# A change to a kernel

A Trainium2 kernel in raw Bass. Each change is traced through the code before it is run; then its result is given, and at the end why.

## The inputs

The reference program's inputs, by name, type and shape:

~~~text
x: float32 [4, 256, 256]
ctx_1024: float32 [4, 256, 128]
L0_xattn_in_proj_w: float32 [256, 128]
L0_xattn_conv_w: float32 [256, 4]
L0_xattn_conv_b: float32 [256]
L0_xattn_x_proj_w: float32 [40, 256]
L0_xattn_dt_proj_w: float32 [256, 8]
L0_xattn_dt_proj_b: float32 [256]
L0_xattn_A_log: float32 [256, 16]
L0_xattn_D: float32 [256]
L0_ffn_w_gate: float32 [1024, 256]
L0_ffn_w_up: float32 [1024, 256]
L0_ffn_w_down: float32 [256, 1024]
L1_xattn_in_proj_w: float32 [256, 128]
L1_xattn_conv_w: float32 [256, 1, 4]
L1_xattn_conv_b: float32 [256]
L1_xattn_x_proj_w: float32 [40, 256]
L1_xattn_dt_proj_w: float32 [256, 8]
L1_xattn_dt_proj_b: float32 [256]
L1_xattn_A_log: float32 [256, 16]
L1_xattn_D: float32 [256]
L1_ffn_gate_w: float32 [256, 8]
L1_ffn_w1: float32 [8, 256, 176]
L1_ffn_w3: float32 [8, 256, 176]
L1_ffn_w2: float32 [8, 176, 256]
~~~

## The kernel

This version passes the check below. Parts that the changes do not touch are left out, as marked.

~~~python
import numpy as np
import concourse.bass as bass
from concourse import mybir
from contextlib import ExitStack
P = 128
B, L, DX = 4, 256, 256
TOK = B * L
CH = 512
NB = CH // L
NCH = TOK // CH
TT = CH // P
DM, DI, DS, DR, DC = 128, 256, 16, 8, 4
HV = DI // P
EB = P // DS
# ... lines 15 to 20 left out
NE, EI = 8, 176
MOE = NE * EI
EPS = 1e-5
NPART = 3
PADW = DC - 1 + L
LEAD = 4
NDA, NHB = 5, 9
SUMLAG = 7
def tiles_of(p):
    return HID // P if p < NCH else MOE // P
def first_tile(p):
    return sum(tiles_of(i) for i in range(p))
def schedule():
    at = {}
    def put(slot, *step):
# ... lines 36 to 87 stand in the diff
def bank_uses():
    uses = []
# ... lines 90 to 107 stand in the diff
USE = bank_uses()
def build(nc, x, ctx_t, in_proj_t, channel, x_proj_t, dt_proj_t, a_log, w_gate_t, w_up_t, w_down_t,
          route_w, w1_t, w3_t, w2_t, sel_spread, sel_sum, perm, ident, sel_weight, small, out):
    f32, bf16, u32 = mybir.dt.float32, mybir.dt.bfloat16, mybir.dt.uint32
    ALU, ACT = mybir.AluOpType, mybir.ActivationFunctionType
    ctx = ExitStack()
    with ctx:
        def sb(name, shape, dt=f32):
            return ctx.enter_context(nc.sbuf_tensor(name, shape, dt))
        def sem(name):
            return ctx.enter_context(nc.semaphore(name))
        xs = sb("xs", [P, TOK // P, DX])
        ctxt = sb("ctxt", [P, TOK])
        inp = sb("inp", [P, 2, HV, P])
        chan = sb("chan", [P, 2, HV, 7])
        xpr = sb("xpr", [P, 2, HV, DR + 2 * DS])
# ... lines 124 to 129 left out
        hid = sb("hid", [P, MOE // P, CH])
        sels32 = hid[0:NPART * 32, 4, :].rearrange("p (j n) -> p j n", j=4)
        selw32 = hid[0:NPART * NE, 0:3, :].rearrange("p a n -> p (a n)")[:, 0:MOE]
# ... lines 133 to 135 left out
        sml = sb("sml", [P, NE + TT])
        sels = sb("sels", [NPART * 32, 4, P], bf16)
        selw = sb("selw", [NPART * NE, MOE], bf16)
        aneg = sb("aneg", [P, 2, BP])
        xbc = sb("xbc", [P, 2, HV, 2, EB, DS])
        dperm = sb("dperm", [P, 2, HV, P])
        xpad = sb("xpad", [P, HV, NB, PADW])
        conv = sb("conv", [P, HV, NB, L])
        u = sb("u", [P, 2, HV, CH])
        brep = sb("brep", [P, 2, CH])
# ... lines 146 to 155 stand in the diff
        hst = sb("hst", [P, NHB, CH])
        sz = sb("sz", [P, HV, CH])
        bns = [sb(f"bns{i}", [P, TT, 6]) for i in range(2)]
        mv = [sb(f"mv{i}", [P, TT, 2]) for i in range(2)]
        ve = [sb(f"ve{i}", [P, TT]) for i in range(2)]
        rstd = [sb(f"rstd{i}", [P, TT]) for i in range(2)]
        shift = sb("shift", [P, TT])
        xn = sb("xn", [P, TT, DX])
        xnt = sb("xnt", [P, KX, CH])
        th = sb("th", [P, 2, CH])
        lg = sb("lg", [P, TT, NE])
        top = sb("top", [P, TT, NE])
        tix = sb("tix", [P, TT, NE], u32)
# ... lines 169 to 176 left out
        wtok = sb("wtok", [P, TT, NE])
        whb = sb("whb", [P, TT, NPART, NE], bf16)
        wr = sb("wr", [P, TT, 2, NE])
        wprt = sb("wprt", [P, TT, NPART, NE])
        wts = sb("wts", [NPART * NE, CH], bf16)
        def bank(name):
            return ctx.enter_context(nc.psum_tensor(name, [P, CH], f32))
# ... lines 184 to 186 left out
        gen = [bank(f"gen{i}") for i in range(3)]
        in_ctx, in_sel, in_x, in_ffn, in_moe, in_w = (sem(n) for n in (
            "in_ctx", "in_sel", "in_x", "in_ffn", "in_moe", "in_w"))
        consts_made, a_exp, a_made = sem("consts_made"), sem("a_exp"), sem("a_made")
# ... lines 191 to 207 stand in the diff
        block = ctx.enter_context(nc.Block())
        NIN = {"ctx": 5, "sel": 4, "x": 1, "ffn": 3, "moe": 4}
        def full(eng, use):
            b, n = USE[use]
            eng.wait_ge(bank_full[b], n + 1)
            return gen[b]
        def free(ins, use):
            ins.then_inc(bank_read[USE[use][0]], 1)
        def wait_read(eng, use):
            b, n = USE[use]
            eng.wait_ge(bank_read[b], n + 1)
# ... lines 219 to 228 stand in the diff
            for k in range(NPART):
                for s in range(4):
                    sync.dma_start(stack[32 * k:32 * k + 32, h, :, s, :],
                                   parts[32 * s:32 * s + 32, k, :, h, :]).then_inc(stacked[h], 16)
        @block.sync
        def _(sync):
            sync.dma_start(ctxt[:], ctx_t).then_inc(in_ctx, 16)
            sync.dma_start(inp[:], in_proj_t).then_inc(in_ctx, 16)
            sync.dma_start(chan[:], channel).then_inc(in_ctx, 16)
            sync.dma_start(xpr[:], x_proj_t).then_inc(in_ctx, 16)
# ... lines 239 to 243 left out
            sync.dma_start(xs[:], x).then_inc(in_x, 16)
            sync.dma_start(idn[:], ident).then_inc(in_moe, 16)
            sync.dma_start(sml[:], small).then_inc(in_moe, 16)
            sync.dma_start(selw32, sel_weight).then_inc(in_moe, 16)
            sync.dma_start(rw[:], route_w).then_inc(in_moe, 16)
# ... lines 249 to 260 left out
            for c in range(NCH):
                for i in range(2):
                    p = NCH + c
                    wait_read(sync, ("down", p, i))
                    t = TT * c + 2 * i
                    sync.dma_start(out[:, t:t + 2, :], xs[:, t:t + 2, :]).then_inc(stored, 16)
            sync.wait_ge(stored, 16 * 2 * NCH)
        @block.tensor
        def _(pe):
            def claim(use):
                b, n = USE[use]
                if n >= 1:
                    pe.wait_ge(bank_read[b], n)
                return gen[b]
            def done(ins, use):
                ins.then_inc(bank_full[USE[use][0]], 1)
            def project(p):
                lay, c = divmod(p, NCH)
                if p == 0:
                    pe.wait_ge(in_ctx, 16 * NIN["ctx"])
                for h in range(HV):
# ... lines 282 to 300 stand in the diff
                for h in range(HV):
                    ps = claim(("project_dt", p, h))
                    done(nc.tensor.matmul(ps[:], dtp[:, lay, h, :], dtlo[:], start=True, stop=True),
                         ("project_dt", p, h))
            def spread(k, quantity, banks, ready):
# ... lines 306 to 308 left out
                if i == 0:
                    pe.wait_ge(stacked[h], 16 * 4 * NPART * (p + 1))
                nc.tensor.matmul(banks[k % 2][:], sels[:, j, :], stack[:, h, quantity, s, :],
                                 start=True, stop=True).then_inc(ready, 1)
# ... lines 313 to 320 left out
            def sum_batch(m):
# ... lines 322 to 324 left out
                if s == 0:
                    if half >= 1:
                        pe.wait_ge(y_gated, half)
                    if m == 0:
                        pe.wait_ge(consts_made, 2)
# ... lines 330 to 332 left out
                for j in range(4):
                    last = nc.tensor.matmul(yps[32 * j:32 * j + 32, :], sely[:, s, :], hst[:, (4 * m + j) % NHB, :],
                                            start=False, stop=(s == 3), skip_group_check=True)
                last.then_inc(y_summed, 1)
            def turn_y(p):
                if p == 0:
                    pe.wait_ge(in_moe, 16 * NIN["moe"])
                pe.wait_ge(y_gated, 2 * (p + 1))
                for i in range(2):
                    ps = claim(("turn_y", p, i))
                    for t in range(2):
                        for h in range(HV):
                            last = nc.tensor.transpose(ps[:, t * DX + h * P:t * DX + (h + 1) * P],
                                                       sz[:, h, (2 * i + t) * P:(2 * i + t + 1) * P], idn[:])
                    done(last, ("turn_y", p, i))
            def turn_x(p):
                pe.wait_ge(ffn_normed, p + 1)
                for k in range(KX):
                    ps = claim(("turn_x", p, k))
                    for t in range(TT):
                        last = nc.tensor.transpose(ps[:, t * P:(t + 1) * P], xn[:, t, k * P:(k + 1) * P], idn[:])
                    done(last, ("turn_x", p, k))
            def route(p):
                for k in range(KX):
                    wait_read(pe, ("turn_x", p, k))
                ps = claim(("route", p))
                for t in range(TT):
                    for k in range(KX):
                        last = nc.tensor.matmul(ps[:, t * NE:(t + 1) * NE], xnt[:, k, t * P:(t + 1) * P],
                                                rw[:, k, :], start=(k == 0), stop=(k == KX - 1))
                done(last, ("route", p))
            def turn_w(p):
                pe.wait_ge(weights_made, p - NCH + 1)
                ps = claim(("turn_w", p))
                for t in range(TT):
                    last = nc.tensor.transpose(ps[0:NPART * NE, t * P:(t + 1) * P],
                                               wprt[:, t].rearrange("p k e -> p (k e)"), idn[:])
                done(last, ("turn_w", p))
            def gate_or_up(p, t, which):
                if which == "gate" and t == 0:
                    for k in range(KX):
                        wait_read(pe, ("turn_x", p, k))
                    if p == 0:
                        pe.wait_ge(in_ffn, 16 * NIN["ffn"])
                    if p == NCH:
                        pe.wait_ge(in_w, 16 * 3)
                w = ((wg, wu) if p < NCH else (w1, w3))[which == "up"]
                ps = claim((which, p, t))
                for k in range(KX):
                    last = nc.tensor.matmul(ps[:], w[:, k, t * P:(t + 1) * P], xnt[:, k, :],
                                            start=(k == 0), stop=(k == KX - 1))
                done(last, (which, p, t))
            def weight(p, t):
                if t == 0:
                    wait_read(pe, ("turn_w", p))
                ps = claim(("weight", p, t))
                done(nc.tensor.matmul(ps[:], selw[:, t * P:(t + 1) * P], wts[:], start=True, stop=True),
                     ("weight", p, t))
            def down(p, t):
                n = tiles_of(p)
                i, o = divmod(t, 2)
                if o == 0:
                    ps = claim(("down", p, i))
                    wait_hidden(pe, first_tile(p) + n - 1)
                else:
                    ps = gen[USE[("down", p, i)][0]]
                for k in range(n):
                    last = nc.tensor.matmul(ps[:, o * DX:(o + 1) * DX], hid[:, k, t * P:(t + 1) * P],
                                            wc[:, k, :], start=(k == 0), stop=(k == n - 1))
                if o == 1:
                    done(last, ("down", p, i))
            for slot in SLOTS:
# ... lines 405 to 408 left out
                m, r = divmod(slot - SUMLAG, 4)
                if r == 0 and 0 <= m < NBLK // 4:
                    sum_batch(m)
                for kind, p, *at in AT.get(slot, []):
# ... lines 413 to 419 stand in the diff
                        turn_y(p)
                    elif kind == "turn_x":
                        turn_x(p)
                    elif kind == "route":
                        route(p)
                    elif kind == "turn_w":
                        turn_w(p)
                    elif kind == "gate":
# ... lines 428 to 435 stand in the diff
        def _(act):
            steps = [0]
            def then(ins):
                steps[0] += 1
                ins.then_inc(act_step, 1)
                act.wait_ge(act_step, steps[0])
            def pad(p):
                if p == 0:
                    act.wait_ge(zeroed, 1)
# ... lines 445 to 451 stand in the diff
            def conv_silu(p):
                lay = p // NCH
# ... lines 454 to 495 stand in the diff
                    act.wait_ge(a_made, 1)
                    act.wait_ge(zeroed, 2)
                if k >= NDA:
                    act.wait_ge(scanned, k - NDA + 1)
                act.wait_ge(delta_spread, k + 1)
                nc.scalar.activation(da[:, k % NDA, :, 1:], dps[k % 2][:].rearrange("p (b l) -> p b l", b=NB)[:, :, 1:],
                                     ACT.Exp, scale=aneg[:, p // NCH, b:b + 1]).then_inc(decayed, 1)
            def gate_silu(p):
                act.wait_ge(gate_shift, p + 1)
                if p >= 1:
                    full(act, ("turn_y", p - 1, 1))
                for t in range(TT):
                    b, h = divmod(t, HV)
                    nc.scalar.activation(sz[:, h, b * L:(b + 1) * L], xs[:, TT * (p % NCH) + t, :], ACT.Silu,
                                         bias=shift[:, t:t + 1], scale=rstd[0][:, t:t + 1]).then_inc(gate_ready, 1)
            def keep_xt(p):
                for k in range(KX):
                    ps = full(act, ("turn_x", p, k))
                    ins = nc.scalar.activation(xnt[:, k, :], ps[:], ACT.Copy)
                    free(ins, ("turn_x", p, k))
            def tanh(p, t):
                n = first_tile(p) + t
                ps = full(act, ("gate", p, t))
                if n >= 2:
                    wait_hidden(act, n - 2)
                nc.scalar.activation(th[:, n % 2, :], ps[:], ACT.Tanh, scale=0.5).then_inc(tanh_ready, 1)
            act.wait_ge(in_sel, 16 * NIN["sel"])
            nc.scalar.activation(aneg[:], alog[:], ACT.Exp).then_inc(a_exp, 1)
            for slot in SLOTS:
                if 0 <= slot + LEAD < NBLK:
                    decay(slot + LEAD)
                for kind, p, *at in AT.get(slot, []):
                    if kind == "pad":
                        pad(p)
# ... lines 530 to 542 stand in the diff
                        keep_xt(p)
                    elif kind == "tanh":
                        tanh(p, at[0])
                    elif kind == "route_exp":
                        act.wait_ge(routed, p - NCH + 1)
                        nc.scalar.activation(e21[:], d21[:], ACT.Exp).then_inc(route_expd, 1)
                    elif kind == "keep_w":
                        ps = full(act, ("turn_w", p))
                        ins = nc.scalar.activation(wts[:], ps[0:NPART * NE, :], ACT.Copy)
                        free(ins, ("turn_w", p))
        @block.vector
        def _(dve):
            steps = [0]
            def then(ins):
# ... lines 557 to 596 stand in the diff
                if k % BP == 0:
                    wait_read(dve, ("project_bc", p, 0))
                nc.vector.tensor_tensor(ups[k % 2][:], ups[k % 2][:], brep[:, p % 2, :], ALU.mult)\
                    .then_inc(weighted, 1)
            def scan(k):
# ... lines 602 to 605 left out
                nc.vector.tensor_tensor_scan(hst[:, k % NHB, :], da[:, k % NDA].rearrange("p b l -> p (b l)"),
                                             ups[k % 2][:], 0.0, ALU.mult, ALU.add).then_inc(scanned, 1)
            def gate_y(half):
                p, h = divmod(half, HV)
# ... lines 610 to 629 stand in the diff
                                               op0=ALU.mult, op1=ALU.mult).then_inc(gate_shift, 1)
            def add_y(p):
                c = p % NCH
                for i in range(2):
                    ps = full(dve, ("turn_y", p, i))
                    t = TT * c + 2 * i
                    rows = xs[:, t:t + 2, :].rearrange("p a b -> p (a b)")
# ... lines 637 to 670 stand in the diff
                rows = xs[:, t:t + 2, :].rearrange("p a b -> p (a b)")
                ins = nc.vector.tensor_tensor(rows, ps[:], rows, ALU.add)
                free(ins, ("down", p, i))
            def top2(p):
                ps = full(dve, ("route", p))
                ins = nc.vector.tensor_copy(lg[:].rearrange("p t e -> p (t e)"), ps[:, 0:TT * NE])
# ... lines 677 to 684 stand in the diff
                dve.wait_ge(route_expd, p - NCH + 1)
                then(nc.vector.tensor_scalar(s21[:], e21[:], 1.0, None, ALU.add))
                then(nc.vector.reciprocal(p1[:], s21[:]))
                then(nc.vector.tensor_tensor(p2[:], e21[:], p1[:], ALU.mult))
                for t in range(TT):
                    nc.vector.tensor_scalar(m1[:, t, :], sml[:, 0:NE], tif[:, t, 0:1], p1[:, t:t + 1],
                                            ALU.is_equal, ALU.mult)
                    ins = nc.vector.tensor_scalar(m2[:, t, :], sml[:, 0:NE], tif[:, t, 1:2], p2[:, t:t + 1],
                                                  ALU.is_equal, ALU.mult)
                then(ins)
                then(nc.vector.tensor_tensor(wtok[:], m1[:], m2[:], ALU.add))
                left = wtok[:]
                for k in range(NPART):
                    then(nc.vector.tensor_copy(whb[:, :, k, :], left))
# ... lines 699 to 702 left out
            nc.vector.memset(xpad[:, :, :, 0:DC - 1], 0.0).then_inc(zeroed, 1)
# ... lines 704 to 711 left out
            ins.then_inc(consts_made, 1)
            dve.wait_ge(in_sel, 16 * NIN["sel"])
            nc.vector.tensor_copy(sels[:], sels32)
            for lay in range(2):
                for h in range(HV):
                    ins = nc.vector.tensor_scalar(dperm[:, lay, h, :], prm[:], chan[:, lay, h, 6:7], None, ALU.mult)
            ins.then_inc(consts_made, 1)
            dve.wait_ge(a_exp, 1)
            nc.vector.tensor_scalar(aneg[:], aneg[:], -1.0, None, ALU.mult).then_inc(a_made, 1)
            for slot in SLOTS:
# ... lines 722 to 726 left out
                if r == 0 and 0 <= half < NBLK // BH:
                    gate_y(half)
                if slot == 0:
# ... lines 730 to 745 stand in the diff
                        add_y(p)
                    elif kind == "ffn_norm":
                        ffn_norm(p)
                    elif kind == "top2":
# ... lines 750 to 757 stand in the diff
        def _(pool):
            def times_c(k):
                p = k // BP
                pool.wait_ge(scanned, k + 1)
                if k % BP == 0:
# ... lines 763 to 781 stand in the diff
    a = {k: np.ascontiguousarray(v) for k, v in inputs.items()}
    f = np.float32
    q = np.arange(P)
    chan_of_q = 32 * (q // 8 % 4) + 8 * (q // 32) + q % 8
    order = np.concatenate([h * P + chan_of_q for h in range(HV)])
    layers = ("L0_xattn_", "L1_xattn_")
    def stacked(name, lay_out):
        return np.stack([lay_out(a[n + name]) for n in layers])
    def rows(w):
        return w[order].reshape(HV, P, -1).transpose(1, 0, 2)
# ... lines 792 to 808 left out
        "route_w": k_tiles(a["L1_ffn_gate_w"]),
# ... lines 810 to 827 left out
~~~

## The check

Each version is built for the chip and then run in the instruction-level simulator with its race detector on. The run must end, and the outputs must be finite and agree with the reference within bounds. A version can fail by a data race, a semaphore race, a deadlock, NaN or inf, wrong values, a read of memory that it has not written, or a refusal by the build. The simulator fills memory that was never written with NaN and refuses most reads of bytes that still belong to an earlier tile.

## Change 1, to the kernel above

~~~diff
--- before.py
+++ after.py
@@ -36,52 +36,72 @@
         at.setdefault(slot, []).append(step)
     for p in range(NPASS):
         s = BP * (p - 1)
-        put(s + 0, "project", p)
-        put(s + 1, "pad", p)
-        put(s + 2, "conv", p, 0)
-        put(s + 3, "conv", p, 1)
-        put(s + 5, "conv_silu", p)
-        put(s + 6, "project_bc", p)
-        put(s + 7, "keep_bc", p)
-        put(s + 8, "project_dt", p)
-        put(s + 9, "dt_exp", p)
-        put(s + 10, "delta", p)
-        for q in range(2):
-            put(s + 11 + q, "hi", p, q)
-            put(s + 12 + q, "rest", p, q)
-            put(s + 13 + q, "mid", p, q)
-            put(s + 14 + q, "lo", p, q)
+        put(s - 12, "project", p)
+        put(s - 10, "pad", p)
+        for k in range(DC):
+            put(s - 8 + k, "tap", p, k)
+        put(s - 3, "conv_silu", p)
+        for i in range(3):
+            put(s - 1 + i, "project_bc", p, i)
+            put(s + 1 + i, "keep_bc", p, i)
+        put(s + 4, "project_dt", p)
+        put(s + 6, "dt_bias", p)
+        put(s + 7, "dt_abs", p)
+        put(s + 8, "dt_exp", p)
+        put(s + 9, "dt_ln", p)
+        put(s + 11, "round_up", p)
+        for h, k in ((0, s + 12), (1, s + 14)):
+            put(k, "lost", p, h)
+            put(k + 1 + h, "log_sum", p, h)
+            put(k + 2 + 2 * h, "delta", p, h)
+            put(k + 4 + 2 * h, "delta_u", p, h)
+        for (q, h), k in zip(((0, 0), (1, 0), (0, 1), (1, 1)), (s + 15, s + 17, s + 19, s + 21)):
+            put(k, "hi", p, q, h)
+            put(k + 2, "rest", p, q, h)
+            put(k + 3, "mid", p, q, h)
+            put(k + 5, "lo", p, q, h)
         s = BP * p
-        put(s + 3, "gate_stats", p)
-        put(s + 4, "gate_rstd", p)
-        put(s + 5, "gate_shift", p)
-        put(s + 6, "gate_silu", p)
+        put(s + 10, "gate_stats", p)
+        put(s + 11, "gate_aggr", p)
+        put(s + 12, "gate_rstd", p)
+        put(s + 14, "gate_shift", p)
+        put(s + 15, "gate_silu", p)
         s = BP * (p + 1)
-        put(s + 4, "turn_y", p)
-        put(s + 5, "add_y", p)
-        put(s + 6, "ffn_rstd", p)
-        put(s + 7, "ffn_norm", p)
-        put(s + 9, "turn_x", p)
-        put(s + 10, "keep_xt", p)
         moe = p >= NCH
-        if moe:
-            put(s + 11, "route", p)
-            put(s + 12, "top2", p)
-            put(s + 13, "route_exp", p)
-            put(s + 14, "route_w", p)
-            put(s + 15, "turn_w", p)
-            put(s + 16, "keep_w", p)
+        put(s + 7, "turn_y", p)
+        put(s + 8, "add_y", p)
+        put(s + 9, "ffn_stats", p)
+        put(s + 10, "ffn_aggr", p)
+        put(s + 11, "ffn_rstd", p)
+        put(s + 13, "ffn_norm", p)
+        put(s + 14, "turn_x", p)
+        put(s + 15, "keep_xt", p)
         n = tiles_of(p)
         for i in range(2 * n):
-            k = s + (16 + (i * 3) // 4 if moe else 11 + i)
+            k = s + 17 + i
             put(k, "gate" if i % 2 == 0 else "up", p, i // 2)
-            put(k + 1, "tanh" if i % 2 == 0 else "hidden", p, i // 2)
-        k = s + (32 if moe else 28)
+            if i % 2 == 0:
+                put(k + 1, "tanh", p, i // 2)
+                put(k + 1, "silu", p, i // 2)
+            else:
+                put(k + 1, "hidden", p, i // 2)
+        k = s + 17 + 2 * n + 1
+        if moe:
+            put(s + 17, "route", p)
+            put(s + 18, "top2", p)
+            put(s + 20, "route_exp", p)
+            put(s + 22, "route_w", p)
+            put(s + 24, "turn_w", p)
+            put(s + 25, "keep_w", p)
+            for t in range(n):
+                j = s + max(27 + t, 20 + 2 * t)
+                put(j, "weight", p, t)
+                put(j + 1, "weigh", p, t)
+            k = s + 20 + 2 * n
         for t in range(TT):
-            put(k + t, "down", p, t)
-        put(k + TT // 2, "add_down", p, 0)
-        put(k + TT, "add_down", p, 1)
-        put(k + TT, "store", p)
+            put(k + t + t // 2, "down", p, t)
+        put(k + 2, "add_down", p, 0)
+        put(k + 5, "add_down", p, 1)
     return at
 AT = schedule()
 SLOTS = range(min(AT), max(AT) + 1)
@@ -90,18 +110,10 @@
     for slot in SLOTS:
         for step in AT.get(slot, []):
             kind, p = step[0], step[1]
-            if kind in ("project", "project_dt"):
-                uses += [(kind, p, h) for h in range(HV)]
-            elif kind == "project_bc":
-                uses += [(kind, p, i) for i in range(3)]
-            elif kind in ("turn_y", "turn_x"):
-                uses += [(kind, p, h) for h in range(2)]
-            elif kind in ("route", "turn_w", "gate"):
+            if kind in ("project", "project_dt", "turn_y", "turn_x"):
+                uses += [(kind, p, i) for i in range(2)]
+            elif kind in ("project_bc", "route", "turn_w", "gate", "up", "weight"):
                 uses.append(step)
-            elif kind == "up":
-                uses.append(step)
-                if p >= NCH:
-                    uses.append(("weight",) + step[1:])
             elif kind == "down" and step[2] % 2 == 0:
                 uses.append(("down", p, step[2] // 2))
     return {u: (n % 3, n // 3) for n, u in enumerate(uses)}
@@ -146,10 +158,10 @@
         crep = sb("crep", [P, 2, CH])
         dtlo = sb("dtlo", [DR, CH])
         dtv = conv[:].rearrange("p h b l -> p (h b l)")
-        dta = sb("dta", [P, HV * CH])
         dtt = sb("dtt", [P, HV * CH])
         dtl = sb("dtl", [P, HV * CH])
-        val = sb("val", [P, 2, HV * CH])
+        dta = sb("dta", [P, HV * CH])
+        val = sb("val", [P, 2, HV, CH])
         parts = sb("parts", [P, NPART, 2, HV, CH], bf16)
         stack = sb("stack", [NPART * 32, HV, 2, 4, CH], bf16)
         da = sb("da", [P, NDA, NB, L])
@@ -191,17 +203,20 @@
         zeroed = sem("zeroed")
         bank_full = [sem(f"bank_full{i}") for i in range(3)]
         bank_read = [sem(f"bank_read{i}") for i in range(3)]
-        convolved, u_ready = sem("convolved"), sem("u_ready")
-        dt_ready, val_ready = sem("dt_ready"), sem("val_ready")
+        tapped, u_ready = sem("tapped"), sem("u_ready")
+        abs_ready, exp_ready, ln_ready, rounded, lost_ready, log_summed = (sem(n) for n in (
+            "abs_ready", "exp_ready", "ln_ready", "rounded", "lost_ready", "log_summed"))
+        delta_ready, delta_u_ready = sem("delta_ready"), sem("delta_u_ready")
         hi_ready, rest_ready, mid_ready, lo_ready = (sem(n) for n in (
             "hi_ready", "rest_ready", "mid_ready", "lo_ready"))
         stacked = [sem(f"stacked{h}") for h in range(HV)]
         delta_spread, decayed, u_spread, weighted, scanned, c_weighted, y_summed, y_gated = (sem(n) for n in (
             "delta_spread", "decayed", "u_spread", "weighted", "scanned", "c_weighted", "y_summed", "y_gated"))
-        gate_var, gate_rstd, gate_shift, gate_ready = (sem(n) for n in (
-            "gate_var", "gate_rstd", "gate_shift", "gate_ready"))
-        ffn_var, ffn_rstd, ffn_normed, tanh_ready = (sem(n) for n in (
-            "ffn_var", "ffn_rstd", "ffn_normed", "tanh_ready"))
+        stats_made, aggregated, var_ready, rstd_ready = (
+            [sem(f"{n}_{norm}") for norm in ("gate", "ffn")]
+            for n in ("stats_made", "aggregated", "var_ready", "rstd_ready"))
+        gate_shift, gate_ready, ffn_normed, tanh_ready = (sem(n) for n in (
+            "gate_shift", "gate_ready", "ffn_normed", "tanh_ready"))
         routed, route_expd, weights_made = (sem(n) for n in ("routed", "route_expd", "weights_made"))
         stored = sem("stored")
         act_step, dve_step, pool_step = sem("act_step"), sem("dve_step"), sem("pool_step")
@@ -219,10 +234,12 @@
         def wait_hidden(eng, n):
             p = max(i for i in range(NPASS) if first_tile(i) <= n)
             wait_read(eng, ("up" if p < NCH else "weight", p, n - first_tile(p)))
+        def order(p, q, h):
+            return 4 * p + 2 * h + q + 1
         def stack_parts(sync, p, h):
-            sync.wait_ge(hi_ready, 2 * (p + 1))
-            sync.wait_ge(mid_ready, 2 * (p + 1))
-            sync.wait_ge(lo_ready, 2 * (p + 1))
+            sync.wait_ge(hi_ready, order(p, 1, h))
+            sync.wait_ge(mid_ready, order(p, 1, h))
+            sync.wait_ge(lo_ready, order(p, 1, h))
             if p >= 1:
                 sync.wait_ge(delta_spread, BP * (p - 1) + BH * (h + 1))
                 sync.wait_ge(u_spread, BP * (p - 1) + BH * (h + 1))
@@ -282,19 +299,18 @@
                     ps = claim(("project", p, h))
                     done(nc.tensor.matmul(ps[:], inp[:, lay, h, :], ctxt[:, c * CH:(c + 1) * CH],
                                           start=True, stop=True), ("project", p, h))
-            def project_bc(p):
+            def project_bc(p, i):
                 lay = p // NCH
-                pe.wait_ge(u_ready, 2 * (p + 1))
-                if p == 0:
-                    pe.wait_ge(consts_made, 1)
-                for i in range(3):
-                    ps = claim(("project_bc", p, i))
-                    for h in range(HV):
-                        lhs = (xbc[:, lay, h, i].rearrange("p c n -> p (c n)") if i < 2
-                               else xpr[:, lay, h, 0:DR])
-                        o = ps[:] if i < 2 else ps[0:DR, :]
-                        last = nc.tensor.matmul(o, lhs, u[:, p % 2, h, :], start=(h == 0), stop=(h == HV - 1))
-                    done(last, ("project_bc", p, i))
+                if i == 0:
+                    pe.wait_ge(u_ready, 2 * (p + 1))
+                    if p == 0:
+                        pe.wait_ge(consts_made, 1)
+                ps = claim(("project_bc", p, i))
+                for h in range(HV):
+                    lhs = xbc[:, lay, h, i].rearrange("p c n -> p (c n)") if i < 2 else xpr[:, lay, h, 0:DR]
+                    o = ps[:] if i < 2 else ps[0:DR, :]
+                    last = nc.tensor.matmul(o, lhs, u[:, p % 2, h, :], start=(h == 0), stop=(h == HV - 1))
+                done(last, ("project_bc", p, i))
             def project_dt(p):
                 lay = p // NCH
                 wait_read(pe, ("project_bc", p, 2))
@@ -413,7 +429,7 @@
                     if kind == "project":
                         project(p)
                     elif kind == "project_bc":
-                        project_bc(p)
+                        project_bc(p, at[0])
                     elif kind == "project_dt":
                         project_dt(p)
                     elif kind == "turn_y":
@@ -428,8 +444,8 @@
                         gate_or_up(p, at[0], "gate")
                     elif kind == "up":
                         gate_or_up(p, at[0], "up")
-                        if p >= NCH:
-                            weight(p, at[0])
+                    elif kind == "weight":
+                        weight(p, at[0])
                     elif kind == "down":
                         down(p, at[0])
         @block.scalar
@@ -445,7 +461,7 @@
                 for h in range(HV):
                     ps = full(act, ("project", p, h))
                     if p >= 1:
-                        act.wait_ge(convolved, 2 * (p - 1) + h + 1)
+                        act.wait_ge(tapped, DC * HV * p)
                     ins = nc.scalar.activation(xpad[:, h, :, DC - 1:], ps[:].rearrange("p (b l) -> p b l", b=NB),
                                                ACT.Copy)
                     free(ins, ("project", p, h))
@@ -454,42 +470,49 @@
                 if p >= 2:
                     act.wait_ge(y_summed, 8 * (p - 2) + 5)
                 for h in range(HV):
-                    act.wait_ge(convolved, 2 * p + h + 1)
+                    act.wait_ge(tapped, DC * HV * p + HV * (DC - 1) + h + 1)
                     nc.scalar.activation(u[:, p % 2, h, :], conv[:, h].rearrange("p b l -> p (b l)"), ACT.Silu,
                                          bias=chan[:, lay, h, 4:5]).then_inc(u_ready, 1)
-            def keep_bc(p):
-                if p >= 2:
+            def keep_bc(p, i):
+                if p >= 2 and i == 0:
                     act.wait_ge(weighted, BP * (p - 1))
+                if p >= 2 and i == 1:
                     act.wait_ge(c_weighted, BP * (p - 1))
-                for i, dst in enumerate((brep[:, p % 2, :], crep[:, p % 2, :], dtlo[:])):
-                    ps = full(act, ("project_bc", p, i))
-                    ins = nc.scalar.activation(dst, ps[:] if i < 2 else ps[0:DR, :], ACT.Copy)
-                    free(ins, ("project_bc", p, i))
+                ps = full(act, ("project_bc", p, i))
+                dst = (brep[:, p % 2, :], crep[:, p % 2, :], dtlo[:])[i]
+                free(nc.scalar.activation(dst, ps[:] if i < 2 else ps[0:DR, :], ACT.Copy), ("project_bc", p, i))
+            def dt_bias(p):
+                if p >= 1:
+                    act.wait_ge(delta_ready, 2 * p)
+                for h in range(HV):
+                    ps = full(act, ("project_dt", p, h))
+                    free(nc.scalar.activation(dtv[:, h * CH:(h + 1) * CH], ps[:], ACT.Identity,
+                                              bias=chan[:, p // NCH, h, 5:6]), ("project_dt", p, h))
+            def dt_abs(p):
+                for h in range(HV):
+                    wait_read(act, ("project_dt", p, h))
+                if p >= 1:
+                    act.wait_ge(lost_ready, 2 * p)
+                nc.scalar.activation(dtt[:], dtv, ACT.Abs).then_inc(abs_ready, 1)
             def dt_exp(p):
-                lay = p // NCH
+                act.wait_ge(abs_ready, p + 1)
+                nc.scalar.activation(dtt[:], dtt[:], ACT.Exp, scale=-1.0).then_inc(exp_ready, 1)
+            def dt_ln(p):
+                act.wait_ge(exp_ready, p + 1)
                 if p >= 1:
-                    act.wait_ge(val_ready, 2 * p)
-                for h in range(HV):
-                    ps = full(act, ("project_dt", p, h))
-                    ins = nc.scalar.activation(dtv[:, h * CH:(h + 1) * CH], ps[:], ACT.Identity,
-                                               bias=chan[:, lay, h, 5:6])
-                    free(ins, ("project_dt", p, h))
-                for h in range(HV):
-                    wait_read(act, ("project_dt", p, h))
-                then(nc.scalar.activation(dta[:], dtv, ACT.Abs))
-                then(nc.scalar.activation(dtt[:], dta[:], ACT.Exp, scale=-1.0))
-                nc.scalar.activation(dtl[:], dtt[:], ACT.Ln, bias=1.0).then_inc(dt_ready, 1)
-            def hi(p, q):
-                act.wait_ge(val_ready, 2 * p + q + 1)
+                    act.wait_ge(log_summed, 2 * p)
+                nc.scalar.activation(dtl[:], dtt[:], ACT.Ln, bias=1.0).then_inc(ln_ready, 1)
+            def hi(p, q, h):
+                if q == 0:
+                    act.wait_ge(delta_ready, 2 * p + h + 1)
+                else:
+                    act.wait_ge(delta_u_ready, 2 * p + h + 1)
                 if p >= 1:
-                    for h in range(HV):
-                        act.wait_ge(stacked[h], 16 * 4 * NPART * p)
-                nc.scalar.activation(parts[:, 0, q].rearrange("p h t -> p (h t)"), val[:, q, :], ACT.Copy)\
-                    .then_inc(hi_ready, 1)
-            def mid(p, q):
-                act.wait_ge(rest_ready, 2 * p + q + 1)
-                nc.scalar.activation(parts[:, 1, q].rearrange("p h t -> p (h t)"), val[:, q, :], ACT.Copy)\
-                    .then_inc(mid_ready, 1)
+                    act.wait_ge(stacked[h], 16 * 4 * NPART * p)
+                nc.scalar.activation(parts[:, 0, q, h, :], val[:, q, h, :], ACT.Copy).then_inc(hi_ready, 1)
+            def mid(p, q, h):
+                act.wait_ge(rest_ready, order(p, q, h))
+                nc.scalar.activation(parts[:, 1, q, h, :], val[:, q, h, :], ACT.Copy).then_inc(mid_ready, 1)
             def decay(k):
                 p, b = divmod(k, BP)
                 if k == 0:
@@ -530,13 +553,19 @@
                     elif kind == "conv_silu":
                         conv_silu(p)
                     elif kind == "keep_bc":
-                        keep_bc(p)
+                        keep_bc(p, at[0])
+                    elif kind == "dt_bias":
+                        dt_bias(p)
+                    elif kind == "dt_abs":
+                        dt_abs(p)
                     elif kind == "dt_exp":
                         dt_exp(p)
+                    elif kind == "dt_ln":
+                        dt_ln(p)
                     elif kind == "hi":
-                        hi(p, at[0])
+                        hi(p, *at)
                     elif kind == "mid":
-                        mid(p, at[0])
+                        mid(p, *at)
                     elif kind == "gate_silu":
                         gate_silu(p)
                     elif kind == "keep_xt":
@@ -557,40 +586,31 @@
                 steps[0] += 1
                 ins.then_inc(dve_step, 1)
                 dve.wait_ge(dve_step, steps[0])
-            def taps(p, h):
-                lay = p // NCH
-                wait_read(dve, ("project", p, h))
+            def tap(p, k):
+                for h in range(HV):
+                    w = chan[:, p // NCH, h, k:k + 1]
+                    if k == 0:
+                        wait_read(dve, ("project", p, h))
+                        if p >= 1:
+                            dve.wait_ge(delta_ready, 2 * (p - 1) + h + 1)
+                        ins = nc.vector.tensor_scalar(conv[:, h], xpad[:, h, :, 0:L], w, None, ALU.mult)
+                    else:
+                        dve.wait_ge(tapped, DC * HV * p + HV * (k - 1) + h + 1)
+                        ins = nc.vector.scalar_tensor_tensor(out=conv[:, h], in0=xpad[:, h, :, k:k + L], scalar=w,
+                                                             in1=conv[:, h], op0=ALU.mult, op1=ALU.add)
+                    ins.then_inc(tapped, 1)
+            def round_up(p):
+                dve.wait_ge(exp_ready, p + 1)
                 if p >= 1:
-                    dve.wait_ge(u_ready, 2 * (p - 1) + h + 1)
-                then(nc.vector.tensor_scalar(conv[:, h], xpad[:, h, :, 0:L], chan[:, lay, h, 0:1], None, ALU.mult))
-                for k in range(1, DC):
-                    ins = nc.vector.scalar_tensor_tensor(out=conv[:, h], in0=xpad[:, h, :, k:k + L],
-                                                         scalar=chan[:, lay, h, k:k + 1], in1=conv[:, h],
-                                                         op0=ALU.mult, op1=ALU.add)
-                    if k < DC - 1:
-                        then(ins)
-                    else:
-                        ins.then_inc(convolved, 1)
-            def delta(p):
-                dve.wait_ge(dt_ready, p + 1)
+                    dve.wait_ge(delta_ready, 2 * p)
+                nc.vector.tensor_scalar(dta[:], dtt[:], 1.0, -1.0, ALU.add, ALU.add).then_inc(rounded, 1)
+            def delta(p, h):
+                dve.wait_ge(log_summed, 2 * p + h + 1)
                 if p >= 1:
-                    dve.wait_ge(mid_ready, 2 * p)
-                then(nc.vector.tensor_scalar(dta[:], dtt[:], 1.0, -1.0, ALU.add, ALU.add))
-                then(nc.vector.tensor_tensor(dta[:], dtt[:], dta[:], ALU.subtract))
-                then(nc.vector.tensor_tensor(dta[:], dta[:], dtl[:], ALU.add))
-                then(nc.vector.scalar_tensor_tensor(out=val[:, 0, :], in0=dtv, scalar=0.0, in1=dta[:],
-                                                    op0=ALU.max, op1=ALU.add))
-                nc.vector.tensor_tensor(val[:, 1, :], val[:, 0, :], u[:, p % 2].rearrange("p h t -> p (h t)"),
-                                        ALU.mult).then_inc(val_ready, 2)
-            def rest_of(p, q):
-                dve.wait_ge(hi_ready, 2 * p + q + 1)
-                nc.vector.tensor_tensor(val[:, q, :], val[:, q, :], parts[:, 0, q].rearrange("p h t -> p (h t)"),
-                                        ALU.subtract).then_inc(rest_ready, 1)
-            def lo(p, q):
-                dve.wait_ge(mid_ready, 2 * p + q + 1)
-                nc.vector.tensor_tensor(parts[:, 2, q].rearrange("p h t -> p (h t)"), val[:, q, :],
-                                        parts[:, 1, q].rearrange("p h t -> p (h t)"),
-                                        ALU.subtract).then_inc(lo_ready, 1)
+                    dve.wait_ge(lo_ready, order(p - 1, 0, h))
+                nc.vector.scalar_tensor_tensor(out=val[:, 0, h, :], in0=dtv[:, h * CH:(h + 1) * CH], scalar=0.0,
+                                               in1=dta[:, h * CH:(h + 1) * CH], op0=ALU.max, op1=ALU.add)\
+                    .then_inc(delta_ready, 1)
             def times_b(k):
                 p = k // BP
                 dve.wait_ge(u_spread, k + 1)
@@ -610,20 +630,25 @@
                 dve.wait_ge(y_summed, 4 * half + 4)
                 dve.wait_ge(gate_ready, TT * (p + 1))
                 nc.vector.tensor_tensor(sz[:, h, :], yps[:], sz[:, h, :], ALU.mult).then_inc(y_gated, 1)
-            def stats(which, tiles):
-                for i, t in enumerate(tiles):
-                    then(nc.vector.bn_stats(bns[which][:, i, :], xs[:, t, :]))
-                    then(nc.vector.bn_aggr(mv[which][:, i, :], bns[which][:, i, :]))
-                return nc.vector.tensor_scalar(ve[which][:], mv[which][:, :, 1], EPS, None, ALU.add)
+            def stats(which, c):
+                for i in range(TT):
+                    nc.vector.bn_stats(bns[which][:, i, :], xs[:, TT * c + i, :]).then_inc(stats_made[which], 1)
+            def aggregate(which, n):
+                for i in range(TT):
+                    dve.wait_ge(stats_made[which], TT * n + i + 1)
+                    nc.vector.bn_aggr(mv[which][:, i, :], bns[which][:, i, :]).then_inc(aggregated[which], 1)
+                dve.wait_ge(aggregated[which], TT * (n + 1))
+                nc.vector.tensor_scalar(ve[which][:], mv[which][:, :, 1], EPS, None, ALU.add)\
+                    .then_inc(var_ready[which], 1)
             def gate_stats(p):
                 if p == 0:
                     dve.wait_ge(in_x, 16 * NIN["x"])
                 if p >= NCH:
                     for i in range(2):
                         wait_read(dve, ("down", p - NCH, i))
-                stats(0, range(TT * (p % NCH), TT * (p % NCH + 1))).then_inc(gate_var, 1)
+                stats(0, p % NCH)
             def gate_shift_of(p):
-                dve.wait_ge(gate_rstd, p + 1)
+                dve.wait_ge(rstd_ready[0], p + 1)
                 if p >= 1:
                     dve.wait_ge(gate_ready, TT * p)
                 nc.vector.scalar_tensor_tensor(out=shift[:], in0=mv[0][:, :, 0], scalar=-1.0, in1=rstd[0][:],
@@ -637,34 +662,35 @@
                     dve.wait_ge(gate_ready, TT * (p + 1))
                     ins = nc.vector.tensor_tensor(rows, ps[:], rows, ALU.add)
                     free(ins, ("turn_y", p, i))
+            def ffn_stats(p):
                 for i in range(2):
                     wait_read(dve, ("turn_y", p, i))
-                stats(1, range(TT * c, TT * (c + 1))).then_inc(ffn_var, 1)
+                stats(1, p % NCH)
             def ffn_norm(p):
                 c = p % NCH
-                dve.wait_ge(ffn_rstd, p + 1)
+                dve.wait_ge(rstd_ready[1], p + 1)
                 for t in range(TT):
                     ins = nc.vector.tensor_scalar(xn[:, t, :], xs[:, TT * c + t, :], mv[1][:, t, 0:1],
                                                   rstd[1][:, t:t + 1], ALU.subtract, ALU.mult)
                 ins.then_inc(ffn_normed, 1)
-            def hidden(p, t):
+            def silu(p, t):
                 n = first_tile(p) + t
                 dve.wait_ge(tanh_ready, n + 1)
                 ps = full(dve, ("gate", p, t))
                 ins = nc.vector.scalar_tensor_tensor(out=th[:, n % 2, :], in0=th[:, n % 2, :], scalar=1.0, in1=ps[:],
                                                      op0=ALU.add, op1=ALU.mult)
                 free(ins, ("gate", p, t))
+            def hidden(p, t):
+                n = first_tile(p) + t
                 wait_read(dve, ("gate", p, t))
                 ps = full(dve, ("up", p, t))
-                dst = th[:, n % 2, :] if p >= NCH else hid[:, t, :]
-                ins = nc.vector.scalar_tensor_tensor(out=dst, in0=th[:, n % 2, :], scalar=0.5, in1=ps[:],
+                ins = nc.vector.scalar_tensor_tensor(out=hid[:, t, :], in0=th[:, n % 2, :], scalar=0.5, in1=ps[:],
                                                      op0=ALU.mult, op1=ALU.mult)
                 free(ins, ("up", p, t))
-                if p >= NCH:
-                    wait_read(dve, ("up", p, t))
-                    ps = full(dve, ("weight", p, t))
-                    ins = nc.vector.tensor_tensor(hid[:, t, :], ps[:], th[:, n % 2, :], ALU.mult)
-                    free(ins, ("weight", p, t))
+            def weigh(p, t):
+                wait_read(dve, ("up", p, t))
+                ps = full(dve, ("weight", p, t))
+                free(nc.vector.tensor_tensor(hid[:, t, :], ps[:], hid[:, t, :], ALU.mult), ("weight", p, t))
             def add_down(p, i):
                 ps = full(dve, ("down", p, i))
                 t = TT * (p % NCH) + 2 * i
@@ -677,8 +703,11 @@
                 free(ins, ("route", p))
                 wait_read(dve, ("route", p))
                 for t in range(TT):
-                    then(nc.vector.max(top[:, t, :], lg[:, t, :]))
-                    then(nc.vector.max_index(tix[:, t, :], top[:, t, :], lg[:, t, :]))
+                    ins = nc.vector.max(top[:, t, :], lg[:, t, :])
+                then(ins)
+                for t in range(TT):
+                    ins = nc.vector.max_index(tix[:, t, :], top[:, t, :], lg[:, t, :])
+                then(ins)
                 then(nc.vector.tensor_copy(tif[:], tix[:, :, 0:2]))
                 nc.vector.tensor_tensor(d21[:], top[:, :, 1], top[:, :, 0], ALU.subtract).then_inc(routed, 1)
             def route_weights(p):
@@ -730,16 +759,20 @@
                     dve.wait_ge(in_moe, 16 * NIN["moe"])
                     nc.vector.tensor_copy(selw[:], selw32).then_inc(consts_made, 1)
                 for kind, p, *at in AT.get(slot, []):
-                    if kind == "conv":
-                        taps(p, at[0])
+                    if kind == "tap":
+                        tap(p, at[0])
+                    elif kind == "round_up":
+                        round_up(p)
                     elif kind == "delta":
-                        delta(p)
-                    elif kind == "rest":
-                        rest_of(p, at[0])
-                    elif kind == "lo":
-                        lo(p, at[0])
+                        delta(p, at[0])
                     elif kind == "gate_stats":
                         gate_stats(p)
+                    elif kind == "gate_aggr":
+                        aggregate(0, p)
+                    elif kind == "ffn_stats":
+                        ffn_stats(p)
+                    elif kind == "ffn_aggr":
+                        aggregate(1, p)
                     elif kind == "gate_shift":
                         gate_shift_of(p)
                     elif kind == "add_y":
@@ -750,8 +783,12 @@
                         top2(p)
                     elif kind == "route_w":
                         route_weights(p)
+                    elif kind == "silu":
+                        silu(p, at[0])
                     elif kind == "hidden":
                         hidden(p, at[0])
+                    elif kind == "weigh":
+                        weigh(p, at[0])
                     elif kind == "add_down":
                         add_down(p, at[0])
         @block.gpsimd
@@ -763,19 +800,56 @@
                     wait_read(pool, ("project_bc", p, 1))
                 nc.gpsimd.tensor_tensor(hst[:, k % NHB, :], hst[:, k % NHB, :], crep[:, p % 2, :], ALU.mult)\
                     .then_inc(c_weighted, 1)
-            def power(which, var, ready, n):
-                pool.wait_ge(var, n + 1)
+            def power(which, n):
+                pool.wait_ge(var_ready[which], n + 1)
                 if n == 0 and which == 0:
                     pool.wait_ge(in_moe, 16 * NIN["moe"])
-                nc.gpsimd.tensor_tensor(rstd[which][:], ve[which][:], sml[:, NE:NE + TT], ALU.pow).then_inc(ready, 1)
+                nc.gpsimd.tensor_tensor(rstd[which][:], ve[which][:], sml[:, NE:NE + TT], ALU.pow)\
+                    .then_inc(rstd_ready[which], 1)
+            def lost(p, h):
+                pool.wait_ge(rounded, p + 1)
+                part = slice(h * CH, (h + 1) * CH)
+                nc.gpsimd.tensor_tensor(dta[:, part], dtt[:, part], dta[:, part], ALU.subtract).then_inc(lost_ready, 1)
+            def log_sum(p, h):
+                pool.wait_ge(ln_ready, p + 1)
+                pool.wait_ge(lost_ready, 2 * p + h + 1)
+                part = slice(h * CH, (h + 1) * CH)
+                nc.gpsimd.tensor_tensor(dta[:, part], dta[:, part], dtl[:, part], ALU.add).then_inc(log_summed, 1)
+            def delta_u(p, h):
+                pool.wait_ge(delta_ready, 2 * p + h + 1)
+                pool.wait_ge(u_ready, 2 * p + h + 1)
+                if p >= 1:
+                    pool.wait_ge(lo_ready, order(p - 1, 1, h))
+                nc.gpsimd.tensor_tensor(val[:, 1, h, :], val[:, 0, h, :], u[:, p % 2, h, :], ALU.mult)\
+                    .then_inc(delta_u_ready, 1)
+            def rest(p, q, h):
+                pool.wait_ge(hi_ready, order(p, q, h))
+                if q == 0:
+                    pool.wait_ge(delta_u_ready, 2 * p + h + 1)
+                nc.gpsimd.tensor_tensor(val[:, q, h, :], val[:, q, h, :], parts[:, 0, q, h, :], ALU.subtract)\
+                    .then_inc(rest_ready, 1)
+            def lo(p, q, h):
+                pool.wait_ge(mid_ready, order(p, q, h))
+                nc.gpsimd.tensor_tensor(parts[:, 2, q, h, :], val[:, q, h, :], parts[:, 1, q, h, :], ALU.subtract)\
+                    .then_inc(lo_ready, 1)
             for slot in SLOTS:
                 if 0 <= slot < NBLK:
                     times_c(slot)
                 for kind, p, *at in AT.get(slot, []):
                     if kind == "gate_rstd":
-                        power(0, gate_var, gate_rstd, p)
+                        power(0, p)
                     elif kind == "ffn_rstd":
-                        power(1, ffn_var, ffn_rstd, p)
+                        power(1, p)
+                    elif kind == "lost":
+                        lost(p, at[0])
+                    elif kind == "log_sum":
+                        log_sum(p, at[0])
+                    elif kind == "delta_u":
+                        delta_u(p, at[0])
+                    elif kind == "rest":
+                        rest(p, *at)
+                    elif kind == "lo":
+                        lo(p, *at)
 def kernel(**inputs):
     import concourse.bacc as bacc
     from concourse.bass_utils import run_bass_kernel_spmd
~~~

### Trace

Step 1. Hunks in order.
- `schedule()`: every step gets a new slot. `conv` becomes four `tap` steps, `project_bc`/`keep_bc` split by `i`, dt work splits into `dt_bias`, `dt_abs`, `dt_exp`, `dt_ln`, `round_up`, `lost`, `log_sum`, `delta`, `delta_u`, and hi/rest/mid/lo split by `h`. `silu` separates from `hidden`, and `weight`/`weigh` separate from `up`/`hidden`.
- `bank_uses()`: same three banks, `weight` now a use at its own slot.
- Buffers: `dta` moves, `val` becomes `[P, 2, HV, CH]`, same size.
- Semaphores: `tapped`, `abs_ready`, `exp_ready`, `ln_ready`, `rounded`, `lost_ready`, `log_summed`, `delta_ready`, `delta_u_ready`, and lists for the norms. Older names go.
- `order(p, q, h)` is added and `stack_parts` uses it. `wait_hidden` stands as context.
- PE: `project_bc(p, i)`, and `weight` dispatched alone.
- ACT: pad, conv_silu, keep_bc, the dt steps, hi and mid.
- DVE: tap, round_up, delta, stats/aggregate, silu, hidden, weigh, top2.
- Pool: power with lists, lost, log_sum, delta_u, rest, lo.

Step 2. Do the tap counts match? For pass p, `tapped` rises k-major: k=0,h=0 gives 8p+1, k=0,h=1 gives 8p+2, k=1,h=0 gives 8p+3. Tap k=1,h=0 waits `DC * HV * p + HV * (k - 1) + h + 1` = 8p+1, its own predecessor. The last, k=3,h=1, waits 8p+6 and makes 8p+8. `conv_silu` h=1 waits 8p+6+1+1 = 8p+8. `pad` for p waits 8p, all taps of pass p-1, before rewriting `xpad`. The counts hold.

Step 3. `dtv` aliases `conv`. Can tap 0 of pass p overwrite a `dtv` still in use? It waits `delta_ready, 2 * (p - 1) + h + 1`. Delta follows `log_summed`, which follows `ln_ready`, `exp_ready` and `abs_ready`, so the Abs read of `dtv` is done as well. That wait closes the question.

Step 4. `dtt`, `dtl`, `dta`. `dt_abs` rewrites `dtt` after `lost_ready` 2p, and `lost` follows `rounded`. The previous `dt_ln` also read `dtt`, but ACT has already waited in `dt_bias` for `delta_ready` 2p, which lies behind `ln_ready`. `dt_ln` waits `log_summed` 2p before rewriting `dtl`. `round_up` waits `delta_ready` 2p before rewriting `dta`. All three buffers are ordered.

Step 5. `order` values for p=0: (q,h) = (0,0) is 1, (1,0) is 2, (0,1) is 3, (1,1) is 4. The slots of `hi` are s+15, s+17, s+19, s+21 in that same order, and rest, mid and lo keep it. `rest` with q=0 overwrites `val[:, 0, h]`, which `delta_u` reads, so it waits `delta_u_ready` 2p+h+1. `delta` of the next pass waits `lo_ready` at `order(p - 1, 0, h)`, `delta_u` at `order(p - 1, 1, h)`. The DMA reads of `parts` are covered by the `stacked[h]` wait in `hi`, since rest, mid and lo chain behind it. No race here.

Step 6. `u[:, p % 2]` is now read by Pool in `delta_u`. `conv_silu` for p+2 waits `y_summed` at 8p+5, the first batch of half 1. That batch needs stacked data whose DMA waited `lo_ready` 4p+4, which needs `delta_u` of both halves. Ordered.

Step 7. New operands: the Pool instructions `lost`, `log_sum`, `delta_u`, `rest` and `lo` touch only SBUF tensors (`dta`, `dtt`, `dtl`, `val`, `u`, `parts`), so the Trainium skill's page on PSUM, which bars this engine from PSUM, is respected. Each Pool core works on its own partitions, and the waits between Pool steps are present in any case.

Step 8. Bank rotation where a projection meets gates. Pass 0 has its gates from slot 49, and pass 3 projects at 32·2-12 = 52. If the dense tiles reach that far, the uses run g0, u0, g1, u1, P0, P1, g2, u2, g3. P1 needs g1 read, by `silu` in slot 52. u2 in slot 54 needs P0 read, by `pad` in slot 54, behind a tanh whose gate was issued in 53. Each reader sits no later than the claim, so this place runs.

Step 9. Stats: `aggregate(which, n)` waits `TT * n + i + 1` for its own bn_stats, then `TT * (n + 1)` aggregates. `ve` is next rewritten after `rstd_ready` was waited in `gate_shift_of` or `ffn_norm`. Those close.

Step 10. The MoE tail, p=2, s = 32·3 = 96, n = 1408/128 = 11. Gate t is at 96+17+2t, tanh t at 96+18+2t: t=0 at 114, t=1 at 116, t=2 at 118. `turn_w` is at 120, `keep_w` at 121, `weight` 0 at 96+27 = 123, `weigh` 0 at 124. Does tanh wait on anything that moved? `tanh` has `if n >= 2: wait_hidden(act, n - 2)`, where n is `first_tile(p) + t`. `wait_hidden` still reads `("up" if p < NCH else "weight", p, n - first_tile(p))`.

Step 11. By hand. For t=0 and t=1, n-2 lies in pass 1, a dense tile, so the wait is on an `up` read long past. For t=2, n-2 = `first_tile(2)`, so p=2 ≥ NCH=2 and the wait is `wait_read(act, ("weight", 2, 0))`. In the old code `hidden` itself read the weight bank in the same slot as the up tile, two tiles earlier. Now that read is `weigh(2, 0)`, slot 124 on DVE.

Step 12. Can slot 124 be reached while ACT stands at slot 118? `weigh` needs `full(dve, ("weight", p, t))`, from `weight(2, 0)` on PE. That one has `if t == 0: wait_read(pe, ("turn_w", p))`, and the bank of `turn_w` is freed only by `keep_w`: `ins = nc.scalar.activation(wts[:], ...)` with `free(ins, ("turn_w", p))`. `keep_w` is an ACT instruction in slot 121, behind the blocked tanh of slot 118 on the same in-order stream. The cycle is tanh(2,2), weigh(2,0), weight(2,0), keep_w(2), tanh(2,2).

Step 13. Could another increment let the tanh through? `bank_read[b]` must reach n+1 for the weight's ordinal n. Each use increments once, and a later use of that bank is claimed only after the earlier ones were read, so the count cannot reach n+1 without this weight's own read. Nothing breaks the cycle.

Step 14. Remaining places: `top2` now batches max then max_index, with `then(ins)` between them on one FIFO engine; `hidden` writes `hid` and `weigh` multiplies in place after `wait_read(dve, ("up", p, t))`. Neither shows a fault.

Step 15. Weighing. The dt chain, taps, parts and norms are ordered by printed waits. The fault met is certain on every schedule: from tile 2 of pass 2 the ACT queue waits for a multiplication whose weights that same queue must first copy out in `keep_w`. The forecast is a deadlock, with omitted lines unlikely to alter it because both ends of the cycle are printed.

Verdict before the run: it deadlocks (chance of passing: 3 in 100).

### Result

The version deadlocked.

~~~text
DeadlockException: Deadlock detected!
simulate(): machine quiescent with 53 timeline(s) still parked — deadlock:
  core 0 I-1222: parked on SemWait { wait: SyncWait { sync_type: semaphore, id: 136, ant_name: Some("scanned"), wait_mode: sem_ge_imm, wait_value: Some(120), wait_reg: None }, receive_overhead_ns: 29 }
  core 0 I-208: parked on SemWait { wait: SyncWait { sync_type: semaphore, id: 115, ant_name: Some("bank_read2"), wait_mode: sem_ge_imm, wait_value: Some(38), wait_reg: None }, receive_overhead_ns: 0 }
  core 0 I-2227: parked on SemWait { wait: SyncWait { sync_type: semaphore, id: 115, ant_name: Some("bank_read2"), wait_mode: sem_ge_imm, wait_value: Some(30), wait_reg: None }, receive_overhead_ns: 8 }
[cut]
~~~

## Trying a fix

Steps 11 and 12 found this. The printed `bank_read2` wait for 30 fits that weight use if dense passes have eight tiles, a count left out. `tanh` must guard only `th`, last read by `hidden`; `down` still needs the weight wait, so `wait_hidden` stays.

~~~diff
--- before.py
+++ after.py
@@ -541,5 +541,6 @@
                 ps = full(act, ("gate", p, t))
                 if n >= 2:
-                    wait_hidden(act, n - 2)
+                    q = max(i for i in range(NPASS) if first_tile(i) <= n - 2)
+                    wait_read(act, ("up", q, n - 2 - first_tile(q)))
                 nc.scalar.activation(th[:, n % 2, :], ps[:], ACT.Tanh, scale=0.5).then_inc(tanh_ready, 1)
             act.wait_ge(in_sel, 16 * NIN["sel"])
~~~

The up tile two earlier is read three slots before the matching `tanh`, so ACT reaches `keep_w` and the weights follow. `hidden` has then finished with that half of `th`, and `weigh` touches only `hid` and its bank. The new risk is the bank rotation from slot 118 on, which the deadlock hid; traced by hand, each claim's reader sits in the same or an earlier slot. Left-out lines keep some doubt. Chance of passing: 90 in 100.

The patched version passed the check.

The run bears out the forecast: the deadlock is gone, and no fault shows behind it in the rest of the bank rotation. The patch cures the fault by waiting for the read that really ends the use of `th`. It gives up no part of the change, and the printed code shows no second place to mend. The count of eight dense tiles is inferred from the printed waits, since the line that sets `HID` is left out; the patched version was not run on a chip.

## Why change 1 failed

The rule comes from the code: an in-order stream must not wait for something that needs its own later instruction. Before change 1, `weight` followed `up` directly and `hidden` read both banks in one step, while `keep_w` at s+16 preceded the first MoE tanh at s+17. A chip would hang too; the Trainium skill's page on debugging hangs names unsatisfiable waits as a cause (not run).

The trace in hindsight. The trace's forecast was right. Steps 10 to 13 decided it. Recounted, the slots 114, 116, 118, 120, 121, 123 and 124 hold, as do the 11 tiles and the start of the wait at tile 2. Step 12's cycle is real but not the one that the run reaches first: PE stops no later than the claim for up tile 3, slot 120, ahead of `turn_w`, because gate tile 2 is read by `silu` behind the same tanh. The waits of the spreads that PE issues around that slot are left out, so it may stop at one of them a little earlier. Step 8 rests on a condition, "If the dense tiles reach that far", because HID is left out; the printed counts 30 and 38 fit 8 tiles. The failing run settled the doubt about omitted lines in step 15 for this cycle. The patched version ran to the end and passed, so the orderings of steps 2 to 9 met no fault there either.

To carry over. When a change moves a buffer's last read into a later step, check every wait that used the old step's bank release as its proxy, and check whether the new release depends on a later instruction of the waiting queue.
